# A change to a kernel

A Trainium2 kernel in raw Bass. Each change is traced through the code before it is run; then its result is given, and at the end why.

## The inputs

From the reference program:

~~~python
kernel_name = 'mk_lm_tower_d2_tok_ids768_r4_b6f0ea'
~~~

The reference program's inputs, by name, type and shape:

~~~text
x: int32 [32, 128]
L0_tok_wte: float32 [50257, 192]
L0_tok_W_proj: float32 [512, 192]
L0_tok_ln_w: float32 [192]
L0_tok_ln_b: float32 [192]
L0_tok_W_val: float32 [512, 192]
L0_tok_W_out: float32 [192, 512]
L0_tok_trace0: float32 [8, 64, 64]
L0_attn_W_qkv: float32 [192, 576]
L0_attn_b_qkv: float32 [576]
L0_ffn_Ws: float32 [192, 8]
L0_ffn_bs: float32 [8]
L0_ffn_W1: float32 [8, 192, 768]
L0_ffn_b1: float32 [8, 768]
L0_ffn_W2: float32 [8, 768, 192]
L0_ffn_b2: float32 [8, 192]
L1_attn_Wqk: float32 [16, 192, 192]
L1_attn_Wvk: float32 [16, 12, 192]
L1_ffn_w1: float32 [192, 768]
L1_ffn_b1: float32 [768]
L1_ffn_w2: float32 [768, 192]
L1_ffn_b2: float32 [192]
L1_ffn_router_w: float32 [192, 3]
L1_ffn_router_b: float32 [3]
L1_ffn_w_down: float32 [3, 192, 8]
L1_ffn_w_up: float32 [3, 8, 192]
~~~

## The kernel

This version passes the check below. Parts that the changes do not touch are left out, as marked.

~~~python
from contextlib import ExitStack
import numpy as np
import concourse.bass as bass
from concourse import mybir
P = 128
SEQS, S, D = 32, 128, 192
TOK = SEQS * S
DA, DB = 128, D - 128
DB1 = DB + 1
HEADS0, PH = 8, 64
EXPERTS, F0 = 8, 768
FC = F0 // P
TILES = TOK // P + EXPERTS - 1
HEADS, HO = 16, D // 16
PAIRS = HEADS // 2
LOW, RANK = 3, 8
RD = LOW * RANK + LOW
GS = 4
GROUPS = SEQS // GS
GT = GS * S
# ... lines 21 to 27 stand in the diff
ACT = mybir.ActivationFunctionType
X = mybir.AxisListType.X
def wait(eng, sem, count):
    if isinstance(count, int) and count <= 0:
        return
    assert isinstance(count, int) or count.min_val > 0
    eng.wait_ge(sem, count)
def qa_col(q):
    return slice(q, q + 1) if isinstance(q, int) else bass.ds(q, 1)
def live(step, lag, n, first=0):
# ... lines 38 to 47 left out
class Region:
    def __init__(self, tensor, size):
        self.tensor, self.size, self.at = tensor, size, 0
    def again(self, at=0):
        r = Region(self.tensor, self.size)
        r.at = at
        return r
    def take(self, *shape):
        n = int(np.prod(shape))
        assert self.at + n <= self.size, (self.at, n, self.size)
        v = self.tensor[:, self.at:self.at + n]
        self.at += n
        if len(shape) == 1:
            return v
        names = "abcd"[:len(shape)]
        return v.rearrange(f"p ({' '.join(names)}) -> p {' '.join(names)}", **dict(zip(names, shape)))
    def view(self, *shape):
        return self.again().take(*shape)
class Shared:
    pass
# ... lines 68 to 80 stand in the diff
        k.rd = keep.take(SEQS, RD)
        k.up = keep.take(D)
        k.b1 = keep.take(FC)
        k.ident = keep.take(P)
        k.pmax = keep.take(SEQS)
        k.slot = keep.take(SEQS).bitcast(U32)
        k.tile_expert = keep.take(TILES).bitcast(I32)
# ... lines 88 to 97 stand in the diff
        k.paced = k.sem("paced")
        k.started = k.sem("started")
# ... lines 100 to 110 stand in the diff
    tok, tok2 = k.rows.view(SEQS, D), k.H
    w = k.work.again()
    nrm = w.take(4, D + 1)
    st, mv, ve, rs = w.take(4, 6), w.take(4, 2), w.take(4, 1), w.take(4, 1)
    t_ = k.turned.again()
    nta, ntb = t_.take(SEQS, S + 1), t_.take(SEQS, S + 1)
    zeros = k.wide.again().take(D)
    sem = k.sem
# ... lines 119 to 124 left out
    with nc.Block() as block:
        @block.sync
        def _(sp):
            sp.dma_start(k.ids, A["ids"]).then_inc(ids_in, 16)
            sp.dma_start(k.ident, A["ident"]).then_inc(ident_in, 16)
            sp.wait_ge(zeros_set, 1)
            sp.dma_start(k.sorted_x.rearrange("(t p) d -> p t d", p=P),
                         zeros.unsqueeze(1).to_broadcast([P, TILES, D])).then_inc(k.zero_filled, 16)
            for g in range(GROUPS):
                sp.wait_ge(landed, GS * (g + 1))
                sp.dma_start(tok2[0:S - 2, GS * g:GS * (g + 1), :], tok[2:S, GS * g:GS * (g + 1), :]
                             ).then_inc(shift_dma[g % 2], 16)
                sp.wait_ge(shift_dma[g % 2], 16 * (g // 2 + 1))
                sp.sem_inc(shifted, GS)
            sp.wait_ge(k.zero_filled, 16)
        @block.gpsimd
        def _(pool):
# ... lines 142 to 149 left out
            for s in range(SEQS + 1):
                if s + 3 < SEQS:
                    gather(s + 3)
                if s < SEQS:
                    pool.wait_ge(tok_dma[s % 4], 16 * (s // 4 + 1))
                    pool.sem_inc(landed, 1)
                if s >= 1:
# ... lines 157 to 159 left out
                    pool.tensor_tensor(ve[:, r, :], mv[:, r, 1:2], k.eps, ALU.add).then_inc(eps_in, 1)
# ... lines 161 to 189 left out
        def _(pe):
            pe.wait_ge(ident_in, 16)
            pe.wait_ge(preset, 6)
            for t, j, _ in steps(pe, SEQS, 1, 4):
                if live(t, 1, SEQS):
                    r, b = (j - 1) % 4, k.bank[(j - 1) % 2]
                    first, last = isinstance(t, int) and t == 1, isinstance(t, int) and t == SEQS
# ... lines 197 to 206 left out
        def _(act):
            act.wait_ge(preset, 6)
            for t, j, _ in steps(act, SEQS, 0, 4):
                act.wait_ge(turned_in, t + 1)
                act.copy(nta[:, t, 1:S + 1], k.bank[j % 2][:, 0:S]).then_inc(turned_out, 1)
                act.copy(ntb[0:DB1, t, 1:S + 1], k.bank[j % 2][0:DB1, S:2 * S]).then_inc(turned_out, 1)
def fold_trace(nc, k, A):
# ... lines 214 to 224 left out
    bank, sem = k.bank, k.sem
# ... lines 226 to 228 left out
    with nc.Block() as block:
        @block.sync
        def _(sp):
            for dst, src in (
                (wq[:, 0, :], A["wq_t"][0:DA, :]), (wq[0:DB, 1, :], A["wq_t"][DA:D, :]),
                (wk[:, 0, :], A["wk_t"][0:DA, :]), (wk[0:DB, 1, :], A["wk_t"][DA:D, :]),
                (la, A["ln"][0:DA, :]), (lb[0:DB1, :], A["ln"][DA:D + 1, :]),
                (lta, A["ln_t"][0:DA, :]), (ltb[0:DB, :], A["ln_t"][DA:D, :]),
                (wvt[:, 0, :], A["w_val_t"][0:DA, :]), (wvt[0:DB, 1, :], A["w_val_t"][DA:D, :]),
                (wpt[:, 0, :], A["w_proj_t"][0:DA, :]), (wpt[0:DB, 1, :], A["w_proj_t"][DA:D, :]),
                (wp[0:PH, :, :], A["w_proj_h"]), (wo[0:PH, :, :], A["w_out_h"]),
                (t0[0:PH, :], A["trace0_h"]),
            ):
                sp.dma_start(dst, src).then_inc(weights_in, 16)
        ALL = 16 * 15
        @block.tensor
        def _(pe):
            def two(out, lhs, rhs, chunk_b, signal=None):
                pe.matmul(out, lhs[0], rhs[0], start=True, stop=False)
                mm = pe.matmul(out, lhs[1], rhs[1], start=False, stop=True)
# ... lines 249 to 269 left out
            for h in range(HEADS0):
                b = (3, 4, 5, 6)[h // 2]
                mm = pe.matmul(bank[b][0:PH, D * (h % 2):D * (h % 2 + 1)], trace[0:PH, PH * h:PH * (h + 1)],
# ... lines 273 to 276 left out
            for c, (lo, hi) in enumerate(((0, DA), (DA, D))):
                for h in range(HEADS0):
                    mm = pe.matmul(bank[c][0:hi - lo, 0:D], xt[0:PH, h, lo:hi], wo[0:PH, h, :],
# ... lines 280 to 286 left out
        def _(act):
            act.wait_ge(weights_in, ALL)
            act.mul(t0s[0:PH, :], t0[0:PH, :], DECAY).then_inc(decayed, 1)
            for c, n in enumerate((DA, DB1)):
                act.wait_ge(gram_done, c + 1)
                act.mul(k.gram[0:n, c, :], bank[c][0:n, 0:D + 1], float(D) ** -0.5).then_inc(gram_out, 1)
        @block.vector
        def _(dve):
# ... lines 295 to 304 left out
            dve.scalar_tensor_tensor(trace[0:PH, :], bank[2][0:PH, :], UPD, t0s[0:PH, :],
                                     ALU.mult, ALU.add).then_inc(copied, 1)
# ... lines 307 to 317 left out
def attend_linear(nc, k, A):
    t_ = k.turned.again()
    nta, ntb = t_.take(SEQS, S + 1), t_.take(SEQS, S + 1)
    H, e2, bank, sem = k.H, k.rows.view(SEQS, D), k.bank, k.sem
# ... lines 322 to 325 left out
    ea, et = w.take(2, D), w.take(4, 2, S)
# ... lines 327 to 330 left out
    st, mv, ve, rs = (w.take(2, 4, n) for n in (6, 2, 1, 1))
    small_in, ones_set = sem("b_small_in"), sem("b_ones")
# ... lines 333 to 335 left out
    s_in, s_out, o_in, added = sem("s_in"), sem("s_out"), sem("o_in"), sem("b_added")
    t2_in, t2_out, l_in, l_out, stored = sem("t2_in"), sem("t2_out"), sem("l_in"), sem("l_out"), sem("e2_stored")
    with nc.Block() as block:
        @block.sync
        def _(sp):
# ... lines 341 to 344 left out
            ):
                sp.dma_start(dst, src).then_inc(small_in, 16)
            wd = k.wide.again()
            k.w1a, k.w1b = wd.take(EXPERTS, F0), wd.take(EXPERTS, F0)
            k.w2e = wd.take(EXPERTS, FC, D)
            for q in range(0, EXPERTS, 2):
                sp.dma_start(k.w1a[:, q:q + 2, :], A["w1_e"][0:DA, q:q + 2, :]).then_inc(k.experts_in, 16)
# ... lines 352 to 365 stand in the diff
            for t, j, _ in steps(pool, SEQS, 9, 4):
                if live(t, 0, SEQS):
                    wait(pool, mixed, t - 3)
                    pool.tensor_copy(na[:, j, :], nta[:, t, 0:S]).then_inc(moved, 1)
                    pool.tensor_copy(nb[0:DB1, j, :], ntb[0:DB1, t, 0:S]).then_inc(moved, 1)
                for i, lag in ((0, 3), (1, 9)):
                    if live(t, lag, SEQS):
# ... lines 373 to 381 left out
        def _(pe):
            pe.wait_ge(small_in, 16 * 6)
            for t, j, _ in steps(pe, SEQS, 9, 4):
# ... lines 385 to 390 left out
                if live(t, 3, SEQS):
# ... lines 392 to 395 left out
                    pe.transpose(bank[1][0:DB, S:2 * S], ea[:, r, DA:D], k.ident).then_inc(t1_in, 1)
# ... lines 397 to 515 left out
def route(nc, k):
    lg, oh_w = k.logits, k.turned.again()
    before = k.consts[:, 0:P]
# ... lines 519 to 522 left out
    low, ex, eq, hot, one = (w.take(SEQS, EXPERTS) for _ in range(5))
# ... lines 524 to 529 left out
    e2, bank, sem = k.rows.view(SEQS, D), k.bank, k.sem
# ... lines 531 to 534 left out
    with nc.Block() as block:
        @block.vector
        def _(dve):
# ... lines 538 to 571 left out
            dve.tensor_copy(k.slot, slot_f).then_inc(slots_ready, 1)
# ... lines 573 to 577 left out
        def _(act):
            act.wait_ge(did, 4)
            act.activation(ex, low, ACT.Exp).then_inc(exp_done, 1)
        @block.tensor
        def _(pe):
            pe.wait_ge(did, 8)
            flat = one.rearrange("p s e -> p (s e)")
            pe.matmul(bank[0][:, 0:SEQS * EXPERTS], before, flat, start=True, stop=True).then_inc(ranked, 1)
            pe.matmul(bank[1][:, 0:SEQS * EXPERTS], square, flat, start=True, stop=True).then_inc(ranked, 1)
        @block.gpsimd
        def _(pool):
            pool.wait_ge(k.zero_filled, 16)
            pool.wait_ge(slots_ready, 1)
            for s in range(SEQS):
                pool.indirect_dma_start(k.sorted_x, bass.IndirectOffsetOnAxis(k.slot[:, s:s + 1], 0),
                                        e2[:, s, :], None).then_inc(scattered, 16)
            pool.wait_ge(scattered, 16 * SEQS)
def experts(nc, k, A):
    t_ = k.turned.again()
# ... lines 597 to 607 stand in the diff
    bound = dict(min_val=0, max_val=EXPERTS - 1)
    with nc.Block() as block:
        @block.sync
        def _(sp):
            sp.dma_start(b2, A["b2_e"].partition_broadcast(P)).then_inc(b2_in, 16)
            for t, j, b in steps(sp, TILES, 1, 3):
                if live(t, 0, TILES):
# ... lines 615 to 623 stand in the diff
                if live(t, 1, TILES):
                    s, r = t - 1, (j - 1) % 3
                    e = pe.value_load(k.tile_expert[0:1, bass.ds(s, 1)], **bound)
                    pe.wait_ge(t_out, 2 * s + 2)
                    wait(pe, gelued, 2 * s)
                    for q in range(2):
                        o, c = bank[q][:, 0:HALF], slice(HALF * q, HALF * (q + 1))
# ... lines 631 to 633 left out
                if live(t, 2, TILES):
                    s, r = t - 2, (j - 2) % 3
                    for q in range(2):
                        pe.wait_ge(gelued, 2 * s + 1 + q)
                        wait(pe, v_out, 2 * s - 1 + q)
                        for c in range(3):
                            mm = pe.transpose(bank[2 + q][:, P * c:P * (c + 1)],
                                              hg[:, r, HALF * q + P * c:HALF * q + P * (c + 1)], k.ident)
                        mm.then_inc(v_in, 1)
                if live(t, 3, TILES):
# ... lines 644 to 647 left out
                    for c in range(FC):
                        mm = pe.matmul(bank[4][:, 0:D], ht[:, r, c, :], k.w2e[:, e, c, :],
                                       start=(c == 0), stop=(c == FC - 1))
                    mm.then_inc(w_in, 1)
                if live(t, 0, TILES):
# ... lines 653 to 655 left out
                    pe.transpose(bank[5][0:DB, P:2 * P], xr[:, j, DA:D], k.ident).then_inc(t_in, 1)
        @block.scalar
        def _(act):
            act.wait_ge(ones_set, 3)
            for t, j, b in steps(act, TILES, 3, 3):
# ... lines 661 to 667 left out
                if live(t, 0, TILES):
                    act.wait_ge(t_in, t + 1)
                    wait(act, u_in, 2 * t - 4)
                    act.copy(xt[:, j, 0, :], bank[5][:, 0:P]).then_inc(t_out, 1)
                    act.copy(xt[0:DB, j, 1, :], bank[5][0:DB, P:2 * P]).then_inc(t_out, 1)
                if live(t, 3, TILES):
                    s = t - 3
                    act.wait_ge(y_ready, s + 1)
                    act.dma_start(k.sorted_y[bass.ds(s * P, P), :], yr[:, j, :]).then_inc(y_dma[j], 16)
            for j in range(3):
                act.wait_ge(y_dma[j], 16 * (TILES // 3))
        @block.vector
        def _(dve):
            for r in range(3):
                dve.memset(xt[DB:DB1, r, 1, :], 1.0).then_inc(ones_set, 1)
            dve.wait_ge(b2_in, 16)
            for t, j, b in steps(dve, TILES, 3, 3):
# ... lines 685 to 692 left out
                if live(t, 3, TILES):
                    s = t - 3
                    e = dve.value_load(k.tile_expert[0:1, bass.ds(s, 1)], **bound)
                    dve.wait_ge(w_in, s + 1)
                    wait(dve, y_dma[j], 16 * (b - 1))
# ... lines 698 to 891 stand in the diff
            dve.memset(vz[:, 1, :], 0.0).then_inc(vz_set, 1)
            for r in range(2):
# ... lines 894 to 991 stand in the diff
    g3 = w.take(SEQS, LOW * RANK)
    low, ex, pr, keep, kp, comb = (w.take(SEQS, LOW) for _ in range(6))
    mx, sm, inv, c1, c2, den, dinv = (w.take(SEQS) for _ in range(7))
    AR = LOW * RANK + 1
# ... lines 996 to 1003 left out
    with nc.Block() as block:
# ... lines 1005 to 1053 left out
        def _(act):
            act.wait_ge(did, 2)
            act.activation(ex, low, ACT.Exp).then_inc(exped, 1)
            act.activation(g3, k.rd[:, :, 0:LOW * RANK], ACT.Gelu).then_inc(gelued3, 1)
            for g in groups(act):
                for f in range(FC):
                    act.wait_ge(u_in, FC * g + f + 1)
                    wait(act, o_in, GS * g)
                    act.activation(ht[:, f, :], bank[f % 3][:, :], ACT.Gelu, bias=k.b1[:, f:f + 1]
                                   ).then_inc(gelued, 1)
        @block.tensor
        def _(pe):
            for g in groups(pe):
                e4 = k.e4_all[:, bass.ds(g * GS, GS), :, :]
                for f in range(FC):
# ... lines 1069 to 1073 left out
                    if f == 4:
                        pe.wait_ge(al_in, g + 1)
                        wait(pe, al_out, g)
                        for j in range(GS):
                            mm = pe.transpose(bank[3][0:AR, S * j:S * (j + 1)], al4[:, j, :], k.ident)
                        mm.then_inc(al_t, 1)
                pe.wait_ge(al_out, g + 1)
                for j in range(GS):
# ... lines 1082 to 1085 left out
                    for f in range(FC):
                        pe.wait_ge(gelued, FC * g + f + 1)
                        mm = pe.matmul(o, ht[:, f, c], k.w2[:, f, :], start=False, stop=(f == FC - 1))
                    mm.then_inc(o_in, 1)
        @block.sync
        def _(sp):
            for g in groups(sp):
                for j in range(GS):
                    sp.wait_ge(summed, GS * g + j + 1)
                    sp.dma_start(out[bass.ds((GS * g + j) * S, S), :], ob[:, j, :]).then_inc(stored[j], 16)
            for j in range(GS):
                sp.wait_ge(stored[j], 16 * GROUPS)
def kernel(**inputs):
# ... lines 1099 to 1104 left out
    rd = np.zeros((D + 1, RD), np.float32)
# ... lines 1106 to 1108 left out
    wz = np.zeros((D, PAIRS, 3 * P), np.float32)
# ... lines 1110 to 1114 left out
    lag = place[None, :] - place[:, None]
# ... lines 1116 to 1119 left out
    arrays = {
# ... lines 1121 to 1128 left out
        "ln_t": np.concatenate([np.diag(ln_w), ln_b[:, None]], axis=1),
        "w_val_t": x["L0_tok_W_val"].T, "w_proj_t": x["L0_tok_W_proj"].T,
        "w_proj_h": x["L0_tok_W_proj"].reshape(HEADS0, PH, D).transpose(1, 0, 2),
        "w_out_h": x["L0_tok_W_out"].T.reshape(HEADS0, PH, D).transpose(1, 0, 2),
        "trace0_h": x["L0_tok_trace0"].transpose(1, 0, 2).reshape(PH, HEADS0 * PH),
        "ws_aug": np.concatenate([x["L0_ffn_Ws"], x["L0_ffn_bs"][None]]),
# ... lines 1135 to 1141 stand in the diff
        "up_aug": np.concatenate([x["L1_ffn_w_up"].reshape(LOW * RANK, D), x["L1_ffn_b2"][None]]),
    }
    nc = bacc.Bacc("TRN2", target_bir_lowering=False, num_devices=1)
    sent, args = {}, {}
    for name, a in arrays.items():
        a = np.ascontiguousarray(a)
# ... lines 1148 to 1153 left out
~~~

## The check

Each version is built for the chip and then run in the instruction-level simulator with its race detector on. The run must end, and the outputs must be finite and agree with the reference within bounds. A version can fail by a data race, a semaphore race, a deadlock, NaN or inf, wrong values, a read of memory that it has not written, or a refusal by the build. The simulator fills memory that was never written with NaN and refuses most reads of bytes that still belong to an earlier tile.

## Change 1, to the kernel above

~~~diff
--- before.py
+++ after.py
@@ -21,7 +21,11 @@
 EPS = 1e-5
 DECAY, LR = 0.99, 0.1
 ALPHA = 0.99
+HG, HP = 2, PAIRS // 2
+HT = HG * S
+WZ = PAIRS * 3 * P + D
 F32 = mybir.dt.float32
+F32R = mybir.dt.float32r
 I32 = mybir.dt.int32
 U32 = mybir.dt.uint32
 ALU = mybir.AluOpType
@@ -68,13 +72,13 @@
 def tower(nc, A, out):
     with ExitStack() as ctx:
         k = Shared()
+        k.ctx = ctx
         k.sem = lambda name: ctx.enter_context(nc.semaphore(name))
         def region(name, size):
             return Region(ctx.enter_context(nc.sbuf_tensor(name, [P, size], F32)), size)
         k.bank = [ctx.enter_context(nc.psum_tensor(f"bank{i}", [P, 512], F32)) for i in range(8)]
-        keep = region("keep", 10700)
+        keep = region("keep", 10316)
         k.H = keep.take(SEQS, D)
-        k.wvk = keep.take(2, D)
         k.w1 = keep.take(2, F0)
         k.w2 = keep.take(FC, D)
         k.rdw = keep.take(2, RD)
@@ -88,10 +92,7 @@
         k.ids = keep.take(SEQS).bitcast(I32)
         k.half_neg = keep.take(1)
         k.eps = keep.take(1)
-        k.wide = region("wide", 2 * EXPERTS * F0 + EXPERTS * FC * D)
-        k.rows = region("rows", SEQS * D)
         k.turned = region("turned", 2 * SEQS * (S + 1))
-        k.work = region("work", 6350)
         k.sorted_x = nc.dram_tensor("sorted_x", (TILES * P, D), F32, kind="Internal").ap()
         k.sorted_y = nc.dram_tensor("sorted_y", (TILES * P, D), F32, kind="Internal").ap()
         k.zero_filled = k.sem("zero_filled")
@@ -100,11 +101,23 @@
         k.late_in = k.sem("late_in")
         k.experts_in = k.sem("experts_in")
         k.wz_in = k.sem("wz_in")
-        embed(nc, k, A)
-        fold_trace(nc, k, A)
-        attend_linear(nc, k, A)
-        route(nc, k)
-        experts(nc, k, A)
+        with ExitStack() as left:
+            k.wide = Region(left.enter_context(nc.sbuf_tensor(
+                "wide", [P, 2 * EXPERTS * F0 + EXPERTS * FC * D], F32)), 2 * EXPERTS * F0 + EXPERTS * FC * D)
+            with ExitStack() as right:
+                k.rows = Region(right.enter_context(nc.sbuf_tensor("rows", [P, SEQS * D], F32, side="right")),
+                                SEQS * D)
+                k.work = Region(right.enter_context(nc.sbuf_tensor("work", [P, 6350], F32, side="right")), 6350)
+                embed(nc, k, A)
+                fold_trace(nc, k, A)
+                attend_linear(nc, k, A)
+                route(nc, k)
+            k.wz = ctx.enter_context(nc.sbuf_tensor("wz_high_and_b", [P, 2, WZ], F32R, side="right"))
+            k.raw_a = ctx.enter_context(nc.sbuf_tensor("wz_a", [P, WZ], F32, side="right"))
+            with nc.sbuf_tensor("wz_b", [P, WZ], F32, side="right") as k.raw_b:
+                pass
+            k.wz_low = ctx.enter_context(nc.sbuf_tensor("wz_low", [P, WZ], F32R, side="right"))
+            experts(nc, k, A)
         attend(nc, k, A)
         feed_forward(nc, k, out)
 def embed(nc, k, A):
@@ -352,14 +365,13 @@
                 sp.dma_start(k.w1b[0:DB1, q:q + 2, :], A["w1_e"][DA:D + 1, q:q + 2, :]).then_inc(k.experts_in, 16)
                 sp.dma_start(k.w2e[:, q:q + 2, :, :], A["w2_e"][:, q:q + 2, :, :]).then_inc(k.experts_in, 16)
             for dst, src in (
-                (k.wvk[:, 0, :], A["wvk_t"][0:DA, :]), (k.wvk[0:DB, 1, :], A["wvk_t"][DA:D, :]),
                 (k.w1[:, 0, :], A["w1_l"][0:DA, :]), (k.w1[0:DB, 1, :], A["w1_l"][DA:D, :]),
                 (k.w2, A["w2_l"]), (k.b1, A["b1_l"]), (k.up[0:LOW * RANK + 1, :], A["up_aug"]),
                 (k.rdw[:, 0, :], A["rd_aug"][0:DA, :]), (k.rdw[0:DB1, 1, :], A["rd_aug"][DA:D + 1, :]),
             ):
                 sp.dma_start(dst, src).then_inc(k.late_in, 16)
             sp.wait_ge(k.experts_in, 16 * 12)
-            sp.wait_ge(k.late_in, 16 * 9)
+            sp.wait_ge(k.late_in, 16 * 7)
         @block.gpsimd
         def _(pool):
             pool.wait_ge(ones_set, 6)
@@ -597,11 +609,10 @@
     xr, xt = t_.take(3, D), t_.take(3, 2, P)
     hg, ht, yr = t_.take(3, F0), t_.take(3, FC, P), t_.take(3, D)
     b2 = t_.take(EXPERTS, D)
-    k.wz = k.rows.view(2, PAIRS, 3 * P)
     bank, sem = k.bank, k.sem
     x_dma = [sem(f"x_dma{i}") for i in range(3)]
     y_dma = [sem(f"y_dma{i}") for i in range(3)]
-    b2_in, ones_set = sem("b2_in"), sem("c_ones")
+    b2_in, ones_set, split = sem("b2_in"), sem("c_ones"), sem("c_split")
     t_in, t_out, u_in, gelued = sem("c_t_in"), sem("c_t_out"), sem("c_u_in"), sem("c_gelued")
     v_in, v_out, w_in, y_ready = sem("c_v_in"), sem("c_v_out"), sem("c_w_in"), sem("c_y_ready")
     HALF = F0 // 2
@@ -615,9 +626,19 @@
                     wait(sp, t_in, t - 2)
                     sp.dma_start(xr[:, j, :], k.sorted_x[bass.ds(t * P, P), :]).then_inc(x_dma[j], 16)
                 if isinstance(t, int) and t == 2:
-                    sp.dma_start(k.wz[:, 0, :, :], A["wz"][0:DA]).then_inc(k.wz_in, 16)
-                    sp.dma_start(k.wz[0:DB, 1, :, :], A["wz"][DA:D]).then_inc(k.wz_in, 16)
-            sp.wait_ge(k.wz_in, 32)
+                    sp.dma_start(k.raw_a[:, :], A["wz"][0:DA]).then_inc(k.wz_in, 16)
+                    sp.dma_start(k.raw_b[0:DB, :], A["wz"][DA:D]).then_inc(k.wz_in, 16)
+                    sp.dma_start(k.raw_b[DB:P, :], A["wz"][DA:D]).then_inc(k.wz_in, 16)
+        @block.gpsimd
+        def _(pool):
+            pool.wait_ge(k.wz_in, 48)
+            pool.tensor_copy(k.wz[:, 0, :], k.raw_a[:, :]).then_inc(split, 1)
+            pool.tensor_copy(k.wz[:, 1, :], k.raw_b[:, :]).then_inc(split, 1)
+            pool.wait_ge(split, 2)
+            pool.tensor_tensor(k.wz[DB:P, 1, :], k.raw_b[DB:P, :], k.wz[DB:P, 1, :], ALU.subtract
+                               ).then_inc(split, 1)
+            pool.wait_ge(split, 3)
+            pool.tensor_tensor(k.wz_low[:, :], k.raw_a[:, :], k.wz[:, 0, :], ALU.subtract).then_inc(split, 1)
         @block.tensor
         def _(pe):
             for t, j, b in steps(pe, TILES, 3, 3):
@@ -698,194 +719,215 @@
                     dve.tensor_tensor(yr[:, j, :], bank[4][:, 0:D], b2[:, e, :], ALU.add).then_inc(y_ready, 1)
 def attend(nc, k, A):
     H, bank, sem = k.H, k.bank, k.sem
-    wz = k.wz
-    w = k.wide.again()
-    z = [(w.take(2 * GS, GT), w.take(GS, GT)) for _ in range(2)]
-    cur, ahead = w.take(2, GT), w.take(2, GT)
-    probs = w.take(2, 2 * GS, S)
+    wz, wz_low = k.wz, k.wz_low
+    VALUES = slice(PAIRS * 3 * P, WZ)
+    et = k.ctx.enter_context(nc.sbuf_tensor("tokens_turned", [P, 2, 4, HT], F32R))
+    AH, BH, AL, BL = range(4)
+    z = [k.ctx.enter_context(nc.sbuf_tensor(f"z{h}", [P, 3, 2, HP, HT], F32R)) for h in range(2)]
+    k.free = Region(k.ctx.enter_context(nc.sbuf_tensor("d_free", [P, 7200], F32)), 7200)
+    w = k.free
+    raw = Region(k.raw_a, WZ)
+    probs = raw.take(2, 2 * HP, S)
+    vk = raw.take(4, D)
     vz = w.take(2, 876)
-    vk, e3 = w.take(GS, D), w.take(2, 2 * P)
+    e3, e3s = w.take(2, 2 * P), w.take(2, 2, 2 * P)
     e4, e4t = w.take(2, D), w.take(2, 2, S)
-    neg, sums, rec = w.take(2, 2 * GS), w.take(2, 2 * GS), w.take(2, 2 * GS)
+    neg, sums, rec = w.take(2, 2 * HP), w.take(2, 2 * HP), w.take(2, 2 * HP)
     st, mv, ve, rs = (w.take(2, 4, n) for n in (6, 2, 1, 1))
     k.e4_all = k.turned.again().take(SEQS, 2, S)
     y = k.turned.again(2112).take(SEQS, D)
-    y_dma = [sem(f"yg_dma{i}") for i in range(GROUPS)]
+    YG = 4
+    y_dma = [sem(f"yg_dma{i}") for i in range(SEQS // YG)]
     vz_set, ones_set = sem("vz_set"), sem("d_ones")
     hy, ln3 = sem("d_hy"), [sem("d3_" + n) for n in ("stats", "aggr", "eps", "rstd", "normed")]
     ln4 = [sem("d4_" + n) for n in ("stats", "aggr", "eps", "rstd", "normed")]
-    t3_in, t3_out, cur_in, vk_in, vk_out = (sem("d_" + n) for n in ("t3_in", "t3_out", "cur_in", "vk_in", "vk_out"))
+    split, t3_in, t3_out, vk_in, vk_out = (sem("d_" + n) for n in ("split", "t3_in", "t3_out", "vk_in", "vk_out"))
     z_in = [sem(f"z_in{c}") for c in range(3)]
+    high_out = [sem(f"z_high_out{c}") for c in range(3)]
     z_out = [sem(f"z_out{c}") for c in range(3)]
     s_in = [sem(f"d_s_in{c}") for c in range(2)]
     maxed = [sem(f"d_maxed{c}") for c in range(2)]
     exped = [sem(f"d_exped{c}") for c in range(2)]
     recip, vz_out, pv_in, added = sem("d_recip"), sem("d_vz_out"), sem("d_pv_in"), sem("d_added")
     t4_in, t4_out, e4_kept, r_in, r_out = (sem("d_" + n) for n in ("t4_in", "t4_out", "e4_kept", "r_in", "r_out"))
-    C = 2 * GS
-    LEAD = 10
+    C = 8
+    LEAD = 6
     N = SEQS * 2
     def substeps(eng):
         for n in range(-LEAD, C):
             yield n // C, n % C
-        with eng.Fori(1, GROUPS - 2, 1) as g:
+        with eng.Fori(1, N // C - 1, 1) as g:
             for c in range(C):
                 yield g, c
-        for n in range(C * (GROUPS - 2), N + 5):
+        for n in range(N - C, N + 5):
             yield n // C, n % C
     def on(n, lo=0, hi=N):
         return not isinstance(n, int) or lo <= n < hi
+    def seq_at(g, at):
+        if at % 4 >= HG:
+            return None, None
+        i = HG * (at // 4) + at % 4
+        q = 4 * g + i
+        return (q, i % 4) if on(q, 0, SEQS) else (None, None)
     def seq_ahead(g, c, lag):
-        c -= lag
-        if c >= C - 2:
-            return GS * (g + 2) + c - (C - 2), (c - (C - 2)) % 4
-        if -2 <= c < 0:
-            return GS * (g + 1) + c + 2, c + 2
-        if 0 <= c < 2:
-            return GS * (g + 1) + c + 2, c + 2
-        return None, None
+        return seq_at(g, c - lag + 6)
     def seq_behind(g, c, lag):
-        c -= lag
-        if c >= GS:
-            return GS * g + c - GS, c - GS
-        if -GS <= c < 0:
-            return GS * (g - 1) + c + GS, c + GS
-        return None, None
-    def seqs_on(q):
-        return q is not None and on(q, 0, SEQS)
+        return seq_at(g, c - lag - 2)
     with nc.Block() as block:
         @block.gpsimd
         def _(pool):
             def gather(q):
                 pool.indirect_dma_start(y[:, q, :], None, k.sorted_y,
                                         bass.IndirectOffsetOnAxis(k.slot[:, q:q + 1], 0)
-                                        ).then_inc(y_dma[q // GS], 16)
+                                        ).then_inc(y_dma[q // YG], 16)
             pool.sem_inc(e4_kept, 2)
-            for q in range(GS):
+            for q in range(YG):
                 gather(q)
-            asked = GS
+            asked = YG
             for g, c in substeps(pool):
                 n = C * g + c
                 for q, r, (stats, aggr, eps_in, rstd, normed), i in (
                         (*seq_ahead(g, c, 0), ln3, 0), (*seq_behind(g, c, 1), ln4, 1)):
-                    if seqs_on(q):
+                    if q is not None:
                         pool.wait_ge(aggr, q + 1)
                         pool.tensor_tensor(ve[:, i, r, :], mv[:, i, r, 1:2], k.eps, ALU.add
                                            ).then_inc(eps_in, 1)
                         pool.wait_ge(eps_in, q + 1)
                         pool.tensor_tensor(rs[:, i, r, :], ve[:, i, r, :], k.half_neg, ALU.pow
                                            ).then_inc(rstd, 1)
+                q, r = seq_ahead(g, c, 1)
+                if q is not None:
+                    pool.wait_ge(ln3[4], q + 1)
+                    wait(pool, t3_in, q - 1)
+                    pool.sem_inc(k.paced)
+                    pool.tensor_copy(e3s[:, r % 2, 0, :].bitcast(F32R), e3[:, r % 2, :]).then_inc(split, 1)
+                    pool.wait_ge(split, 2 * q + 1)
+                    pool.tensor_tensor(e3s[:, r % 2, 1, :], e3[:, r % 2, :], e3s[:, r % 2, 0, :], ALU.subtract
+                                       ).then_inc(split, 1)
                 while isinstance(n, int) and asked < SEQS and asked < 2 * (n + LEAD) + 6:
                     gather(asked)
                     asked += 1
                 q, r = seq_behind(g, c, 3)
-                if seqs_on(q):
+                if q is not None:
                     pool.wait_ge(t4_out, 2 * q + 2)
-                    if isinstance(n, int):
-                        wait(pool, ln3[0], min(SEQS, q + 9))
                     pool.tensor_copy(k.e4_all[:, q, 0, :], e4t[:, r % 2, 0, :]).then_inc(e4_kept, 1)
                     pool.tensor_copy(k.e4_all[0:DB, q, 1, :], e4t[0:DB, r % 2, 1, :]).then_inc(e4_kept, 1)
         @block.tensor
         def _(pe):
             pe.wait_ge(vz_set, 2)
             for g, c in substeps(pe):
-                n, half, j = C * g + c, c // GS, c % GS
-                par = c % 2
+                n, half, j = C * g + c, (c // HG) % 2, c % HG
+                par, slot = c % 2, c // 4
                 cols = slice(S * j, S * (j + 1))
                 if on(n):
                     for i in range(3):
-                        pe.wait_ge(z_out[i], n - j + GS)
-                    pe.wait_ge(cur_in, GS * g + j + 1)
-                    za, zc = z[half]
+                        pe.wait_ge(z_out[i], n - j + HG)
+                    e, zz = et[:, slot], z[half]
                     for odd in range(2):
-                        o = bank[odd][:, :].rearrange("p (a b) -> p a b", a=GS)
+                        o = bank[odd][:, :].rearrange("p (a b) -> p a b", a=HP)
                         rows = slice(DB * odd, DB * (odd + 1))
+                        high, low, b = (zz[:, i, odd, :, cols] for i in range(3))
                         wait(pe, exped[odd], n)
-                        pe.matmul(o, cur[:, 0, cols], za[:, odd::2, cols], start=True, stop=False)
-                        pe.matmul(o, cur[rows, 1, cols], zc[rows, :, cols], start=False, stop=True
+                        pe.matmul(o, e[:, AH, cols], high, start=True, stop=False)
+                        pe.matmul(o, e[:, AL, cols], high, start=False, stop=False)
+                        pe.matmul(o, e[:, AH, cols], low, start=False, stop=False)
+                        pe.matmul(o, e[:, BH, cols], b, start=False, stop=False)
+                        pe.matmul(o, e[rows, BL, cols], zz[rows, 2, odd, :, cols], start=False, stop=True
                                   ).then_inc(s_in[odd], 1)
+                if on(n, -HG, N - HG):
+                    src = et[:, (slot + half) % 2]
+                    wait(pe, t3_out, 4 * g + HG * (slot + half + 1))
+                    for i in (2, 0, 1):
+                        wait(pe, z_out[i], n + HG)
+                        for pp in range(2):
+                            m = 3 * P * (HP * (1 - half) + 2 * j + pp) + P * i
+                            m = slice(m, m + P)
+                            o = bank[2 + i][:, HT * pp:HT * (pp + 1)]
+                            pe.matmul(o, wz[:, 0, m], src[:, AH, :], start=True, stop=False)
+                            pe.matmul(o, wz[:, 0, m], src[:, AL, :], start=False, stop=False)
+                            pe.matmul(o, wz_low[:, m], src[:, AH, :], start=False, stop=False)
+                            pe.matmul(o, wz[:, 1, m], src[:, BH, :], start=False, stop=False)
+                            mm = pe.matmul(o, wz[0:DB, 1, m], src[0:DB, BL, :], start=False, stop=True)
+                        mm.then_inc(z_in[i], 1)
                 if on(n - 1):
                     pe.wait_ge(vz_out, 2 * n)
                     for odd in range(2):
                         pe.wait_ge(exped[odd], n)
                     wait(pe, added, n - 1)
-                    for i in range(2 * GS):
+                    for i in range(2 * HP):
                         mm = pe.matmul(bank[5][:, 0:96], probs[:, 1 - par, i, :], vz[:, 1 - par, 96 * i:96 * i + 96],
-                                       start=(i == 0), stop=(i == 2 * GS - 1))
+                                       start=(i == 0), stop=(i == 2 * HP - 1))
                     mm.then_inc(pv_in, 1)
                 q, r = seq_behind(g, c, 4)
-                if seqs_on(q):
+                if q is not None:
                     pe.wait_ge(t4_out, 2 * q + 2)
+                    wait(pe, r_out, q)
                     pe.matmul(bank[7][:, 256:256 + RD], e4t[:, r % 2, 0, :], k.rdw[:, 0, :],
                               start=True, stop=False)
                     pe.matmul(bank[7][:, 256:256 + RD], e4t[0:DB1, r % 2, 1, :], k.rdw[0:DB1, 1, :],
                               start=False, stop=True).then_inc(r_in, 1)
-                q1 = GS * (g + 1) + j
-                if half == 0 and on(q1, 0, SEQS):
-                    pe.wait_ge(ln3[4], q1 + 1)
-                    wait(pe, t3_out, q1)
-                    wait(pe, vk_out, GS * g + GS)
-                    pe.transpose(bank[6][:, 0:S], e3[:, j % 2, 0:P], k.ident)
-                    pe.transpose(bank[6][:, S:2 * S], e3[:, j % 2, P:2 * P], k.ident).then_inc(t3_in, 1)
+                q, r = seq_ahead(g, c, 2)
+                if q is not None:
+                    pe.wait_ge(split, 2 * q + 2)
+                    wait(pe, t3_out, q)
+                    for i in range(4):
+                        mm = pe.transpose(bank[6][:, S * i:S * (i + 1)],
+                                          e3s[:, r % 2, i // 2, P * (i % 2):P * (i % 2) + P], k.ident)
+                    mm.then_inc(t3_in, 1)
                 q, r = seq_behind(g, c, 3)
-                if seqs_on(q):
+                if q is not None:
                     pe.wait_ge(ln4[4], q + 1)
-                    wait(pe, r_out, q)
+                    wait(pe, t4_out, 2 * q)
                     pe.transpose(bank[7][:, 0:S], e4[:, r % 2, 0:DA], k.ident)
                     pe.transpose(bank[7][0:DB, S:2 * S], e4[:, r % 2, DA:D], k.ident).then_inc(t4_in, 1)
-                if on(n, -GS, N - GS):
-                    src = ahead if half else cur
-                    if half:
-                        pe.wait_ge(t3_out, GS * (g + 2))
-                    else:
-                        pe.wait_ge(cur_in, GS * (g + 1))
-                    if isinstance(n, int) and n == -GS:
-                        pe.wait_ge(k.wz_in, 32)
-                    pair = GS * (1 - half) + j
-                    for i in range(3):
-                        wait(pe, z_out[i], n + GS)
-                        m = slice(P * i, P * (i + 1))
-                        pe.matmul(bank[2 + i][:, :], wz[:, 0, pair, m], src[:, 0, :], start=True, stop=False)
-                        pe.matmul(bank[2 + i][:, :], wz[0:DB, 1, pair, m], src[0:DB, 1, :],
-                                  start=False, stop=True).then_inc(z_in[i], 1)
-                if half == 1 and on(q1, 0, SEQS):
-                    pe.wait_ge(cur_in, q1 + 1)
-                    wait(pe, vk_out, q1)
-                    pe.matmul(bank[6][:, 256:256 + D], cur[:, 0, cols], k.wvk[:, 0, :], start=True, stop=False)
-                    pe.matmul(bank[6][:, 256:256 + D], cur[0:DB, 1, cols], k.wvk[0:DB, 1, :],
-                              start=False, stop=True).then_inc(vk_in, 1)
+                q, r = seq_ahead(g, c, 4)
+                if q is not None:
+                    e, cc = et[:, r // HG], slice(S * (r % HG), S * (r % HG + 1))
+                    o = bank[5][:, 96:96 + D]
+                    wait(pe, vk_out, q)
+                    pe.matmul(o, e[:, AH, cc], wz[:, 0, VALUES], start=True, stop=False)
+                    pe.matmul(o, e[:, AL, cc], wz[:, 0, VALUES], start=False, stop=False)
+                    pe.matmul(o, e[:, AH, cc], wz_low[:, VALUES], start=False, stop=False)
+                    pe.matmul(o, e[:, BH, cc], wz[:, 1, VALUES], start=False, stop=False)
+                    pe.matmul(o, e[0:DB, BL, cc], wz[0:DB, 1, VALUES], start=False, stop=True).then_inc(vk_in, 1)
         @block.scalar
         def _(act):
             act.wait_ge(ones_set, 2)
             for g, c in substeps(act):
-                n, half, j = C * g + c, c // GS, c % GS
+                n, half, j = C * g + c, (c // HG) % 2, c % HG
                 par = c % 2
                 if on(n):
                     for odd in range(2):
                         act.wait_ge(maxed[odd], n + 1)
                         wait(act, pv_in, n - 1)
-                        for i in range(GS):
-                            a = GS * odd + i
+                        for i in range(HP):
+                            a = HP * odd + i
                             ins = act.activation(probs[:, par, a, :], bank[odd][:, S * i:S * (i + 1)], ACT.Exp,
                                                  bias=neg[:, par, a:a + 1], accum_out=sums[:, par, a:a + 1])
                         ins.then_inc(exped[odd], 1)
-                q1 = GS * (g + 1) + j
-                if half == 0 and on(q1, 0, SEQS):
-                    act.wait_ge(t3_in, q1 + 1)
-                    wait(act, z_in[2], C * g + GS)
-                    wait(act, cur_in, GS * (g + 1))
-                    act.copy(ahead[:, :, S * j:S * (j + 1)],
-                             bank[6][:, 0:2 * S].rearrange("p (a b) -> p a b", a=2)).then_inc(t3_out, 1)
+                if on(n, -HG, N - HG):
+                    zz, two = z[1 - half], slice(2 * j, 2 * j + 2)
+                    for i in (2, 0, 1):
+                        act.wait_ge(z_in[i], n + HG + 1)
+                        wait(act, s_in[1], n - j)
+                        b = bank[2 + i][:, :].rearrange("p (a b) -> p a b", a=2)
+                        if i < 2:
+                            act.copy(zz[:, 0, i, two, :], b).then_inc(high_out[i], 1)
+                        else:
+                            act.copy(zz[0:DB, 2, 0, two, :], b[0:DB]).then_inc(high_out[i], 1)
+                            act.copy(zz[DB:P, 2, 1, two, :], b[DB:P]).then_inc(high_out[i], 1)
+                q, r = seq_ahead(g, c, 2)
+                if q is not None:
+                    act.wait_ge(t3_in, q + 1)
+                    wait(act, s_in[1], n - j)
+                    act.copy(et[:, r // HG, :, S * j:S * (j + 1)],
+                             bank[6][:, :].rearrange("p (a b) -> p a b", a=4)).then_inc(t3_out, 1)
                 q, r = seq_behind(g, c, 3)
-                if seqs_on(q):
+                if q is not None:
                     act.wait_ge(t4_in, q + 1)
                     wait(act, e4_kept, 2 * q)
                     act.copy(e4t[:, r % 2, 0, :], bank[7][:, 0:S]).then_inc(t4_out, 1)
                     act.copy(e4t[0:DB, r % 2, 1, :], bank[7][0:DB, S:2 * S]).then_inc(t4_out, 1)
-                if on(n, -GS, N - GS):
-                    act.wait_ge(z_in[1], n + GS + 1)
-                    wait(act, s_in[1], n - j)
-                    act.copy(z[1 - half][0][:, 2 * j + 1, :], bank[3][:, :]).then_inc(z_out[1], 1)
         @block.vector
         def _(dve):
             dve.memset(vz[:, 0, :], 0.0).then_inc(vz_set, 1)
@@ -894,98 +936,99 @@
                 dve.memset(e4t[DB:DB1, r, 1, :], 1.0).then_inc(ones_set, 1)
             dve.wait_ge(vz_set, 2)
             for g, c in substeps(dve):
-                n, half, j = C * g + c, c // GS, c % GS
+                n, half, j = C * g + c, (c // HG) % 2, c % HG
                 par = c % 2
-                q1 = GS * (g + 1) + j
                 if on(n):
                     for odd in range(2):
                         dve.wait_ge(s_in[odd], n + 1)
-                        dve.tensor_reduce(neg[:, par, GS * odd:GS * (odd + 1)],
-                                          bank[odd][:, :].rearrange("p (a b) -> p a b", a=GS),
+                        dve.tensor_reduce(neg[:, par, HP * odd:HP * (odd + 1)],
+                                          bank[odd][:, :].rearrange("p (a b) -> p a b", a=HP),
                                           X, ALU.max, negate=True).then_inc(maxed[odd], 1)
                 q, r = seq_ahead(g, c, 1)
-                if seqs_on(q):
+                if q is not None:
                     dve.wait_ge(ln3[3], q + 1)
-                    wait(dve, t3_in, q - 1)
+                    wait(dve, split, 2 * q - 2)
                     dve.tensor_scalar(e3[:, r % 2, 0:D], H[:, q, :], mv[:, 0, r, 0:1], rs[:, 0, r, :],
                                       ALU.subtract, ALU.mult)
                     dve.tensor_scalar(e3[:, r % 2, D:2 * P], H[:, q, DA:D], mv[:, 0, r, 0:1], rs[:, 0, r, :],
                                       ALU.subtract, ALU.mult).then_inc(ln3[4], 1)
                 q, r = seq_behind(g, c, 2)
-                if seqs_on(q):
+                if q is not None:
                     dve.wait_ge(ln4[3], q + 1)
                     wait(dve, t4_in, q - 1)
                     dve.tensor_scalar(e4[:, r % 2, :], H[:, q, :], mv[:, 1, r, 0:1], rs[:, 1, r, :],
                                       ALU.subtract, ALU.mult).then_inc(ln4[4], 1)
-                if on(n - 1):
-                    dve.wait_ge(pv_in, n)
-                    last = GS * g + (c - 1) % GS if c else GS * g - 1
-                    hcols = slice(96 * (((c - 1) % C) // GS), 96 * (((c - 1) % C) // GS) + 96)
-                    dve.tensor_tensor(H[:, last, hcols], H[:, last, hcols], bank[5][:, 0:96], ALU.add
-                                      ).then_inc(added, 1)
-                q, r = seq_behind(g, c, 4)
-                if seqs_on(q):
-                    dve.wait_ge(r_in, q + 1)
-                    dve.tensor_copy(k.rd[:, q, :], bank[7][:, 256:256 + RD]).then_inc(r_out, 1)
                 qa, ra = seq_ahead(g, c, 0)
-                if seqs_on(qa):
+                if qa is not None:
                     if isinstance(qa, int):
-                        dve.wait_ge(y_dma[qa // GS], 16 * GS)
+                        dve.wait_ge(y_dma[qa // YG], 16 * YG)
                     dve.scalar_tensor_tensor(H[:, qa, :], y[:, qa, :], k.pmax[:, qa_col(qa)], H[:, qa, :],
                                              ALU.mult, ALU.add).then_inc(hy, 1)
-                if half == 1 and on(q1, 0, SEQS):
-                    dve.wait_ge(t3_out, q1 + 1)
-                    if on(n):
-                        dve.wait_ge(s_in[1], n + 1)
-                    wait(dve, z_in[2], C * g + C)
-                    dve.tensor_copy(cur[:, :, S * j:S * (j + 1)], ahead[:, :, S * j:S * (j + 1)]
-                                    ).then_inc(cur_in, 1)
-                if on(n, -GS, N - GS):
-                    dve.wait_ge(z_in[0], n + GS + 1)
-                    wait(dve, s_in[1], n - j)
-                    dve.tensor_copy(z[1 - half][0][:, 2 * j, :], bank[2][:, :]).then_inc(z_out[0], 1)
-                if seqs_on(qa):
-                    dve.wait_ge(hy, qa + 1)
-                    dve.sem_inc(k.paced)
-                    dve.bn_stats(st[:, 0, ra, :], H[:, qa, :]).then_inc(ln3[0], 1)
-                qb, rb = seq_behind(g, c, 1)
-                if seqs_on(qb):
-                    dve.wait_ge(added, n)
-                    dve.sem_inc(k.paced)
-                    dve.bn_stats(st[:, 1, rb, :], H[:, qb, :]).then_inc(ln4[0], 1)
                 if on(n):
                     for odd in range(2):
                         dve.wait_ge(exped[odd], n + 1)
                     dve.reciprocal(rec[:, par, :], sums[:, par, :]).then_inc(recip, 1)
+                if on(n, -HG, N - HG):
+                    zz, two = z[1 - half], slice(2 * j, 2 * j + 2)
+                    for i in (2, 0, 1):
+                        b = bank[2 + i][:, :].rearrange("p (a b) -> p a b", a=2)
+                        if i < 2:
+                            dve.wait_ge(high_out[i], n + HG + 1)
+                            dve.tensor_tensor(zz[:, 1, i, two, :], b, zz[:, 0, i, two, :], ALU.subtract
+                                              ).then_inc(z_out[i], 1)
+                        else:
+                            dve.wait_ge(high_out[i], 2 * (n + HG + 1))
+                            dve.tensor_tensor(zz[DB:P, 2, 0, two, :], b[0:DB], zz[0:DB, 2, 0, two, :],
+                                              ALU.subtract)
+                            dve.tensor_tensor(zz[0:DB, 2, 1, two, :], b[DB:P], zz[DB:P, 2, 1, two, :],
+                                              ALU.subtract).then_inc(z_out[i], 1)
+                if qa is not None:
+                    dve.wait_ge(hy, qa + 1)
+                    dve.sem_inc(k.paced)
+                    dve.bn_stats(st[:, 0, ra, :], H[:, qa, :]).then_inc(ln3[0], 1)
+                if on(n):
+                    q = 4 * g + HG * (c // 4) + j
+                    dve.wait_ge(recip, n + 1)
+                    wait(dve, vk_out, q + 1)
+                    wait(dve, pv_in, n - 1)
+                    for odd in range(2):
+                        at = (HP * odd) * 96 + HO * odd
+                        o = vz[:, par, at:at + 480].rearrange("p (a b) -> p a b", a=HP)[:, :, 0:HO]
+                        v = vk[:, HG * (c // 4) + j, 96 * half:96 * half + 96].rearrange("p (a b) -> p a b", a=HP)
+                        dve.tensor_tensor(o, v[:, :, HO * odd:HO * (odd + 1)],
+                                          rec[:, par, HP * odd:HP * (odd + 1)].unsqueeze(2).to_broadcast(
+                                              [P, HP, HO]), ALU.mult).then_inc(vz_out, 1)
+                q, r = seq_ahead(g, c, 4)
+                if q is not None:
+                    dve.wait_ge(vk_in, q + 1)
+                    dve.tensor_copy(vk[:, r, :], bank[5][:, 96:96 + D]).then_inc(vk_out, 1)
+                if on(n - 1):
+                    dve.wait_ge(pv_in, n)
+                    before = c - 1
+                    last = 4 * g + HG * (before // 4) + before % HG
+                    hcols = 96 * ((before // HG) % 2)
+                    dve.tensor_tensor(H[:, last, hcols:hcols + 96], H[:, last, hcols:hcols + 96],
+                                      bank[5][:, 0:96], ALU.add).then_inc(added, 1)
+                q, r = seq_behind(g, c, 4)
+                if q is not None:
+                    dve.wait_ge(r_in, q + 1)
+                    dve.tensor_copy(k.rd[:, q, :], bank[7][:, 256:256 + RD]).then_inc(r_out, 1)
+                qb, rb = seq_behind(g, c, 1)
+                if qb is not None:
+                    dve.wait_ge(added, n)
+                    dve.sem_inc(k.paced)
+                    dve.bn_stats(st[:, 1, rb, :], H[:, qb, :]).then_inc(ln4[0], 1)
                 for q, r, i, lns in ((qa, ra, 0, ln3), (qb, rb, 1, ln4)):
-                    if seqs_on(q):
+                    if q is not None:
                         dve.wait_ge(lns[0], q + 1)
                         dve.sem_inc(k.paced)
                         dve.bn_aggr(mv[:, i, r, :], st[:, i, r, :]).then_inc(lns[1], 1)
-                if on(n):
-                    dve.wait_ge(recip, n + 1)
-                    wait(dve, vk_out, GS * g + j + 1)
-                    wait(dve, pv_in, n - 1)
-                    for odd in range(2):
-                        at = (GS * odd) * 96 + HO * odd
-                        o = vz[:, par, at:at + 480].rearrange("p (a b) -> p a b", a=GS)[:, :, 0:HO]
-                        v = vk[:, j, 96 * half:96 * half + 96].rearrange("p (a b) -> p a b", a=GS)
-                        dve.tensor_tensor(o, v[:, :, HO * odd:HO * (odd + 1)],
-                                          rec[:, par, GS * odd:GS * (odd + 1)].unsqueeze(2).to_broadcast(
-                                              [P, GS, HO]), ALU.mult).then_inc(vz_out, 1)
-                if on(n, -GS, N - GS):
-                    dve.wait_ge(z_in[2], n + GS + 1)
-                    dve.tensor_copy(z[1 - half][1][:, j, :], bank[4][:, :]).then_inc(z_out[2], 1)
-                if half == 1 and on(q1, 0, SEQS):
-                    dve.wait_ge(vk_in, q1 + 1)
-                    wait(dve, vz_out, 2 * n + 2)
-                    dve.tensor_copy(vk[:, j, :], bank[6][:, 256:256 + D]).then_inc(vk_out, 1)
                 if isinstance(n, int) and n == C - 1:
-                    for i in range(GROUPS):
-                        dve.wait_ge(y_dma[i], 16 * GS)
+                    for i in range(SEQS // YG):
+                        dve.wait_ge(y_dma[i], 16 * YG)
 def feed_forward(nc, k, out):
     H, bank, sem = k.H, k.bank, k.sem
-    w = k.wide.again()
+    w = k.free.again()
     ht, ob = w.take(FC, GT), w.take(GS, D)
     al = w.take(SEQS, LOW * RANK + 1)
     al4, at = w.take(GS, LOW * RANK + 1), w.take(GT)
@@ -1135,7 +1178,7 @@
         "w1_e": np.concatenate([x["L0_ffn_W1"].transpose(1, 0, 2), x["L0_ffn_b1"][None]]),
         "w2_e": x["L0_ffn_W2"].reshape(EXPERTS, FC, P, D).transpose(2, 0, 1, 3),
         "b2_e": x["L0_ffn_b2"],
-        "wz": wz, "wvk_t": x["L1_attn_Wvk"].reshape(D, D).T,
+        "wz": np.concatenate([wz.reshape(D, PAIRS * 3 * P), x["L1_attn_Wvk"].reshape(D, D).T], axis=1),
         "w1_l": x["L1_ffn_w1"], "b1_l": x["L1_ffn_b1"].reshape(FC, P).T,
         "w2_l": x["L1_ffn_w2"].reshape(FC, P, D).transpose(1, 0, 2),
         "rd_aug": rd,
~~~

### Trace

1. Hunks in order.
- Constants: HG=2, HP=4, HT=256, WZ=3264, F32R.
- `tower`: `keep` falls to 10316 and `wvk` goes. `wide` is left; `rows` and `work` are right and freed after `route`. New are `wz`, `raw_a`, `raw_b` and `wz_low`, with `wz_low` over the released `raw_b`.
- `attend_linear`: two DMAs go and the `late_in` count becomes 7.
- `experts`: three raw DMAs, and a gpsimd split block on `split`.
- `attend`: F32R split products, new `et`, `z`, `e3s`, two-sequence halves, `vk` moved to bank 5, t3 on all of bank 6, and the bank 7 waits moved.
- `feed_forward`: scratch comes from `k.free`. The host appends Wvk to `wz`.

2. Space, in fp32 words per partition. keep+turned = 10316+8256 = 18572.
- Early: 18572+21504+6144+6350 = 52570, 210280 B.
- Experts: 18572+21504+6528+3264+3264 = 53132, 212528 B.
- Attend: 18572+13056+2048+12288+7200 = 53164, 212656 B.

The Trainium skill's SBUF page gives about 208 KiB usable, so the largest total leaves little. It fits on these numbers. `raw` holds 2048+768 = 2816 of 3264 words.

3. Can `wz_low` destroy `raw_b` too early? The pool waits `wz_in` 48, the full count of three DMAs. It copies both halves, waits `split` 2, subtracts from `raw_b`, then waits `split` 3 before writing `wz_low`. Every read of `raw_b` has ended. Lateness of `late_in`: 2+3+2 = 7 DMAs, matching the wait.

4. Is the arithmetic right? `e3` holds columns DA:D twice, so BH is the same on both halves of the partitions. `wz[:, 1]` holds high in rows 0:64 and low in 64:128; the K=128 product with BH plus the K=64 product with BL gives three terms. For z, even heads keep high in rows 0:64 and low in 64:128, odd heads the reverse. `e[rows, BL]` with `rows = DB*odd` selects high in both cases. Each DVE subtract has one PSUM input, and its two inputs start on the same partition. The values hold.

5. Schedule, first trips. n=-6 is g=-1, c=2: lag 0 gives at=8, i=4, q=0. t3 for q=0,1 runs at n=-4,-3. At n=-2 the z step has slot=1, half=1, source slot 0, and waits `t3_out` ≥ -4+6 = 2, which has been produced. At n=0, q=2 goes to et slot 1. At n=8, slot 1 is overwritten after `s_in[1]` ≥ 8, so scores 4..7 are done. No cycle appears.

6. y against `e4_all`: the wait on `ln3[0]` is removed. `e4_all[q]` ends at 256q+256 and y[q'] starts at 2112+192q'. For q=31 the overlap reaches q'=31, for q=19 q'=15, so q' never exceeds q. The e4 of q causally follows the `hy` of q. At n=7, `asked` reaches 32 and DVE waits all eight `y_dma`. The removed wait is covered.

7. Bank 5: pv uses columns 0:96, vk 96:288. PE at n waits `added` n-1 before pv, then writes vk. DVE waits `vk_in`, copies vk, and only then reads 0:96 for the add. The next pv waits `added`, so PE and DVE stay apart on the bank.

8. Bank 7: transposes use columns 0:256, the router product 256:283. The old transpose had `wait(pe, r_out, q)`; now it has `wait(pe, t4_out, 2 * q)`, and `r_out` moved to the router product. At c=6, lag 4 gives at=0 (q=4g) and lag 3 gives at=1 (q=4g+1). PE issues router 4g and then transposes 4g+1 into the same bank, without waiting for `r_out` 4g+1. Does DVE read the router columns meanwhile?

9. In a middle trip, vk lag 4 also runs at c=6 (at=8, q=4g+4). On PE the vk product follows the transposes, and DVE waits `vk_in` and copies vk before `tensor_copy(k.rd...)`. MATMULs complete in program order, so the rd read comes after the transposes. The same holds at c=2. PE against DVE is closed there, by the vk wait alone.

10. In the tail that wait disappears. At n=62 (g=7, c=6) the vk index is 32, so `seq_at` returns None. Router 28 and transposes 29 remain, and DVE has only `r_in` 29 before reading bank 7. At n=66 (g=8, c=2) at=-4 gives router q=30 and at=-3 gives transposes q=31; vk is None, and pv and add are off. PE's router waits `t4_out` 62 and `r_out` 30. The transposes wait `ln4[4]` 32, which DVE raised at n=65, and `t4_out` 62, already met. Thus PE goes straight from the router to the transposes while `r_in` 31 releases DVE's read of columns 256:283.

11. Does something else order n=66? DVE's read waits `r_in` only; PE's transposes need no `r_out` 31. Neither the ACT t4 copy nor the pool stands between them. The PSUM page says a TensorE write and a VectorE read in one bank and quadrant collide even at disjoint columns. The bytes are disjoint, so a check by bytes alone would see nothing; by bank it is a conflict. In steady trips the ACT t4 read and the DVE rd read are also unordered, a read-read pair on that bank.

12. Remaining places: e3 reuse waits `split` 2q-2; e3s reuse waits `t3_in` q-1; banks 2 to 4 are refilled after `z_out`, which follows both readers; `high_out[2]` counts two per step and is waited at twice the step. These close.

13. Space, arithmetic, schedule and the other banks hold. The fault expected first is the PSUM bank 7 conflict where the removed `r_out` wait is no longer replaced by the vk wait, with n=66 the tightest. The main doubt is whether disjoint columns are judged by bank.

Verdict before the run: it fails with a data race (chance of passing: 40 in 100).

### Result

The version failed with a data race.

~~~text
PsumBankConflict: PSUM bank conflict (core 0): DVE READ(bank7) and the earlier Activation READ(bank7) both use PSUM bank 7, partitions 0-31, and nothing orders them: the earlier instruction is Activation instruction #557 and engine DVE is only synchronized with Activation instructions through #555.
Prior Instruction I-6997 : ACT TensorCopy out=[dt.float32@d_free_set+4056:[[7200, 64], [1, 128]]] in=[dt.float32@bank7_set+128:[[512, 64], [1, 128]]]  update:S[d_t4_out]++1
Current Instruction I-7733 : DVE TensorCopy wait:S[d_r_in]>=1 out=[dt.float32@keep_set+8886:[[10316, 128], [1, 27]]] in=[dt.float32@bank7_set+256:[[512, 128], [1, 27]]]  update:S[d_r_out]++1
~~~

## Trying a fix

Step 11 names this pair. ACT #557 (`bank7_set+128`, out offset 4056) is the second t4 copy with r=1, so q=1. DVE's `d_r_in>=1` read is q=0, at c=6. Restoring PE's `r_out` wait alone deadlocks: DVE's earlier `vk_in` wait needs a later PE product.

~~~diff
--- before.py
+++ after.py
@@ -879,4 +879,5 @@
                     pe.wait_ge(ln4[4], q + 1)
                     wait(pe, t4_out, 2 * q)
+                    wait(pe, r_out, q)
                     pe.transpose(bank[7][:, 0:S], e4[:, r % 2, 0:DA], k.ident)
                     pe.transpose(bank[7][0:DB, S:2 * S], e4[:, r % 2, DA:D], k.ident).then_inc(t4_in, 1)
@@ -999,4 +1000,8 @@
                                           rec[:, par, HP * odd:HP * (odd + 1)].unsqueeze(2).to_broadcast(
                                               [P, HP, HO]), ALU.mult).then_inc(vz_out, 1)
+                q, r = seq_behind(g, c, 4)
+                if q is not None:
+                    dve.wait_ge(r_in, q + 1)
+                    dve.tensor_copy(k.rd[:, q, :], bank[7][:, 256:256 + RD]).then_inc(r_out, 1)
                 q, r = seq_ahead(g, c, 4)
                 if q is not None:
@@ -1010,8 +1015,4 @@
                     dve.tensor_tensor(H[:, last, hcols:hcols + 96], H[:, last, hcols:hcols + 96],
                                       bank[5][:, 0:96], ALU.add).then_inc(added, 1)
-                q, r = seq_behind(g, c, 4)
-                if q is not None:
-                    dve.wait_ge(r_in, q + 1)
-                    dve.tensor_copy(k.rd[:, q, :], bank[7][:, 256:256 + RD]).then_inc(r_out, 1)
                 qb, rb = seq_behind(g, c, 1)
                 if qb is not None:
~~~

The transposes of q now follow DVE's router read of q-1, and ACT's t4 copy follows them through `t4_in`, in the middle trips and in the tail alike. DVE reads the router columns before it waits for `vk_in`, so the new PE wait closes no cycle. Bank 5 keeps its order of vk copy, then add. Counts and space are unchanged. The remaining risk is another fault, later in the run, that the first one hid. Chance of passing: 77 in 100.

The patched version passed the check.

The run confirms that the printed version passes the check; the patched version was not run on a chip. The new `r_out` wait orders PE's transposes of q, and ACT's copy after them, behind DVE's read of q-1, which cures the fault. It gives up that overlap on bank 7. The `t4_out` wait kept beside it is implied by the router's own wait. That `r_out` alone would deadlock follows from the code; no run tested it.

## Why change 1 failed

The deciding rule, in the message and the Trainium skill's PSUM page, goes by bank and quadrant, reads against reads included. That page measured ScalarE-read with VectorE-read colliding at disjoint columns, mostly with wrong data, so on a chip the two reads could return wrong data when they overlap (this kernel: not run). In the old kernel `wait(pe, r_out, q)` held the transposes, and so ACT's copy.

The trace in hindsight. Step 8 found the decisive swap of `r_out` for `t4_out`, and step 11 named the reported pair in one sentence: "the ACT t4 read and the DVE rd read are also unordered".

The main cause offered was another pair, however. Step 13 is false in "The fault expected first is the PSUM bank 7 conflict where the removed `r_out` wait is no longer replaced by the vk wait": the report comes at n=6, where the vk wait is present, and the pair is ACT against DVE.

The tail conflict of PE's transposes against DVE's router read follows from the code, but no report showed it. In the patched version the `r_out` wait orders that pair too. The doubt about disjoint columns is settled: the checker judges by bank.

To carry over. When a wait on a PSUM bank is swapped or moved, list every engine that reads or writes that bank and check each pair, two readers included, by bank and quadrant; a wait on the producer's engine does not order a second reader that the producer released, unless the producer was already ordered after that reader before the increment.
